# A change to a kernel

A Trainium2 kernel in raw Bass. Each change is traced through the code before it is run; then its result is given, and at the end why.

## The inputs

The reference program's inputs, by name, type and shape:

~~~text
x: float32 [16, 128, 256]
ctx_2048: float32 [16, 128, 256]
L0_xattn_Wq: float32 [512, 256]
L0_xattn_Wk: float32 [256, 64]
L0_xattn_Wv: float32 [256, 64]
L0_xattn_Wsk: float32 [256, 64]
L0_xattn_Wsv: float32 [256, 64]
L0_xattn_Wo: float32 [256, 256]
L0_ffn_w1: float32 [1024, 256]
L0_ffn_w2: float32 [256, 1024]
~~~

## The kernel

This version passes the check below. Parts that the changes do not touch are left out, as marked.

~~~python
from contextlib import ExitStack
import concourse.bass as bass
from concourse import mybir
F32 = mybir.dt.float32
BF16 = mybir.dt.bfloat16
U16 = mybir.dt.uint16
ALU = mybir.AluOpType
ACT = mybir.ActivationFunctionType
AX = mybir.AxisListType
P = 128
HID = 256
H = 32
HK = 8
G = H // HK
D = HID // H
BLK = 32
NI = P // BLK
# ... lines 18 to 21 left out
WIN = WIN_S + WIN_A
NB = 16
NPAIR = NB // 2
DFF = 1024
LN_EPS = 1e-5
Q_EPS = 1e-5
MAGIC = 1.5 * 2.0 ** 23
WINDOW = ((W_SSM, WIN_S + BLK), (BLK, WIN), (0, WIN), (0, WIN))
# ... lines 30 to 32 left out
DATA_ROWS = NCOMB * D
MASK_ROW = 64
SCORE_ROWS = 96
DH = D * HK
# ... lines 37 to 69 left out
    at = MASK_ROW - DATA_ROWS
# ... lines 71 to 78 left out
def xattn_ffn(nc, x_d, ctx_d, wq_d, wk_d, wv_d, wsk_d, wsv_d, wo_d, w1_d, w2_d, qc_d, kc_d, id_d, out_d, v_d):
    with ExitStack() as stack:
        def sb(name, shape, dt=F32):
            return stack.enter_context(nc.sbuf_tensor(name, shape, dt))
        def sem(name):
            return stack.enter_context(nc.semaphore(name))
        def sem2(name):
            return [sem(f"{name}_{i}") for i in range(2)]
        x_all = sb("x_all", [P, NB, HID])
        ctx_in = sb("ctx_in", [P, 2, 2, HID])
        xn = sb("xn", [P, 2, HID])
        act_t = sb("act_t", [P, 4, 2 * P])
# ... lines 91 to 98 stand in the diff
        q_split = sb("q_split", [DH, 3, 2 * NI, G, BLK], BF16)
        q_rest = sb("q_rest", [DH, 2 * NI, G, BLK])
        k_split = sb("k_split", [P, 3, 2, W_SSM + P], BF16)
        k_rest = sb("k_rest", [P, 2, P])
        k_win = sb("k_win", [DH, 3, 2, NI, WIN], BF16)
        q_aug = sb("q_aug", [P, 2, HK, 2, NI, G * BLK], BF16)
        k_aug = sb("k_aug", [P, 2, HK, 2, NI, WIN], BF16)
# ... lines 106 to 110 left out
        probs = sb("probs", [P, 2, 8, 512])
# ... lines 112 to 120 left out
        stats_x1 = sb("stats_x1", [P, NB, 6])
        x1_now = sb("x1_now", [P, HID])
        mv1 = sb("mv1", [P, NB, 2])
        mv2 = sb("mv2", [P, NB, 2])
        rstd1 = sb("rstd1", [P, NB])
        rstd2 = sb("rstd2", [P, NB])
# ... lines 127 to 133 stand in the diff
        bank_pv = psum[:, 4, :]
        bank_tr = psum[:, 5, :]
# ... lines 136 to 162 stand in the diff
        ctx_in_s, qk_moved, v_stored, v_staged, m_moved = map(sem2, ("ctx_loaded", "qk_moved", "v_stored", "v_staged", "m_moved"))
        (wo_zero, wq_ready, wk_ready, ident_ready, const_ready, v_zero, ln1_stats, ln1_rstd, xn_ready,
         act_t_done, act_t_out, q_proj, q_high, q_rest_s, q_parts, k_proj, k_high, k_rest_s, k_parts,
         v_proj, v_out, v_ready, s_done, s_max, nm_step, nm_ready, nm_t_done, nm_t_out, st_done, exp_done,
         pv_done, den_ready, o_ready, wo_done, x1_ready, ln2_stats, ln2_agg, q_mid, k_mid, bn_step, bn2_step, k_low, turn_done, quotient, x1_kept, ones_ready, rows_step) = (sem(n) for n in (
             "wo_zero", "wq_ready", "wk_ready", "ident_ready", "const_ready", "v_zero", "ln1_stats", "ln1_rstd", "xn_ready",
             "act_t_done", "act_t_out", "q_proj", "q_high", "q_rest_s", "q_parts", "k_proj", "k_high", "k_rest_s",
# ... lines 170 to 180 stand in the diff
            if not isinstance(value, int) or value > 0:
                eng.wait_ge(s, value)
        def token_tile(buf, n):
            if isinstance(n, int):
                return buf[:, n, :]
            return buf[:, bass.ds(n, 1), :].rearrange("p o f -> p (o f)")
        def column(buf, n):
            if isinstance(n, int):
                return buf[:, n:n + 1]
            return buf[:, bass.ds(n, 1)]
        def active(it, p, u):
# ... lines 192 to 195 left out
            return J < NPAIR, 0 <= s < NB, 0 <= s - 1 < NB, 0 <= s - 2 < NB
        def run(eng, body, first=1, last=4):
# ... lines 198 to 200 left out
            with eng.Fori(first, last) as it:
                body(it, 0)
                body(it, 1)
# ... lines 204 to 214 stand in the diff
            sp.dma_start(x_all[:, 0:2, :], x_d[0:2].rearrange("b t d -> t b d")).then_inc(x_first, 16)
            sp.dma_start(ctx_in[:, 0], ctx_d[0:2].rearrange("b t d -> t b d")).then_inc(ctx_in_s[0], 16)
            sp.dma_start(wkv_raw[:, 0:2, 0, :], wsk_d.rearrange("(k p) n -> p k n", p=P)).then_inc(wkv_in, 16)
            sp.dma_start(wkv_raw[:, 2:4, 0, :], wk_d.rearrange("(k p) n -> p k n", p=P)).then_inc(wkv_in, 16)
            sp.dma_start(wkv_raw[:, 0:2, 1, :], wsv_d.rearrange("(k p) n -> p k n", p=P)).then_inc(wkv_in, 16)
            sp.dma_start(wkv_raw[:, 2:4, 1, :], wv_d.rearrange("(k p) n -> p k n", p=P)).then_inc(wkv_in, 16)
            sp.dma_start(x_all[:, 2:NB, :], x_d[2:NB].rearrange("b t d -> t b d")).then_inc(x_rest, 16)
# ... lines 222 to 225 left out
            def tables(par, done):
                for b in range(2):
                    sp.dma_start(q_aug[DATA_ROWS:ALL_ROWS, par, :, b].rearrange("p h i q -> p h (i q)").bitcast(U16),
                                 qc_d).then_inc(done, 16)
                sp.dma_start(k_aug[DATA_ROWS:ALL_ROWS, par].rearrange("p h b i w -> p (h b) (i w)").bitcast(U16),
                             kc_d.unsqueeze(1).to_broadcast([CONST_ROWS, 2 * HK, NI * WIN])).then_inc(done, 16)
            tables(0, tab_in)
            def body(it, p):
                J = 2 * it + p
                if not (isinstance(J, int) and J + 1 >= NPAIR):
                    wait(sp, act_t_done, 2 * J)
# ... lines 237 to 242 stand in the diff
                    wait(sp, st_done, 8 * (2 * J - 2))
                    for r in range(NCOMB):
                        sp.dma_start(q_aug[D * r:D * r + D, p].rearrange("d h b i q -> d (h b i q)"),
                                     q_split[:, Q_PART[r]].rearrange("p n g q -> p (n g q)")).then_inc(qk_moved[p], 16)
                    wait(sp, k_parts, J + 1)
                    for r in range(NCOMB):
                        sp.dma_start(k_aug[D * r:D * r + D, p].rearrange("d h b i w -> d (h b i w)"),
# ... lines 250 to 256 left out
                    stage = v_stage[:].rearrange("p l b n -> p l (b n)")
                    for src in range(2):
                        sp.dma_start(stage[64 * src:64 * src + 64, 0:3, :],
                                     v_rows(p, src, [[V_ROW, 2 * BLK], [BLK * V_ROW, NI - 1], [1, V_ROW]])).then_inc(v_staged[p], 16)
                    for half in range(2):
                        part = stage[64 * half:64 * half + 64]
                        sp.dma_start(part[:, 3, :], v_d[p, :, 0:BLK, :]).then_inc(v_staged[p], 16)
# ... lines 264 to 275 stand in the diff
                    n = 2 * it + p
# ... lines 277 to 283 stand in the diff
                wait(pe, xn_ready, 2 * J + b + 1)
                wait(pe, ctx_in_s[p], 16 * (it + 1))
                wait(pe, act_t_out, 2 * J + b)
                wait(pe, nm_t_out, 2 * J - 2)
                for c in range(4):
                    src = ctx_in[:, p, b, :] if c < 2 else xn[:, b, :]
                    mm = pe.transpose(bank_tr[:, c * P:(c + 1) * P], src[:, (c % 2) * P:(c % 2 + 1) * P], ident[:])
                mm.then_inc(act_t_done, 1)
            def project_q(c, J):
# ... lines 293 to 295 left out
                for k in range(4):
                    mm = pe.matmul(bank_q[:, 256 * c:256 * c + 256], wq[:, k, c, :], act_t[:, k, :],
# ... lines 298 to 362 left out
            PIECES = [(0, 0, 1, 0), (0, 1, 2, 0), (0, 2, 3, 0), (0, 3, 1, 1), (1, 0, 2, 1), (1, 1, 3, 1),
                      (1, 2, 0, 2), (1, 3, 2, 3), (1, 3, 3, 4)]
            def values(n, par_v, par_p, b, t, J):
# ... lines 366 to 370 left out
                for c in range(4):
# ... lines 372 to 377 left out
                    mm = pe.matmul(out, sta, mov, start=(n == 0), stop=(n == len(PIECES) - 1), skip_group_check=True,
# ... lines 379 to 381 left out
            def project_out(t, J):
                wait(pe, o_ready, START + t + 1)
                wait(pe, q_rest_s, min(J + 1, NPAIR) if isinstance(J, int) else J + 1)
                wait(pe, x1_ready, START + t)
                for g in range(G):
                    mm = pe.matmul(bank_q[:, 0:HID], o_t[:, g, :], wo[:, g, :], start=(g == 0), stop=(g == G - 1))
                mm.then_inc(wo_done, 1)
            def body(it, p):
                J = 2 * it + p
                for u in range(2):
# ... lines 392 to 397 stand in the diff
                        if k < 8 and has_s:
                            scores(k, s, 1 - p, u)
                        if 1 <= k <= 3 and has_v:
                            for n in range(3 * k - 3, 3 * k):
                                values(n, p, u, u, pv, J)
                        if u == 0 and has_a:
# ... lines 404 to 409 left out
                        if u == 1 and has_a and k == 3:
                            project_v(J)
                        if k >= 4 and has_t:
# ... lines 413 to 455 stand in the diff
                            sta = xq_t[:, n, k, :]
                        else:
                            sta = xq_t[:, bass.ds(n, 1), k, :].rearrange("p o t -> p (o t)")
# ... lines 459 to 487 stand in the diff
            act.dma_start(wq_raw[:], wq_d.rearrange("(k p) n -> p k n", p=P)).then_inc(wq_in, 16)
            act.wait_ge(wo_zero, 1)
# ... lines 490 to 493 left out
            def body(it, p):
# ... lines 495 to 530 left out
                for u in range(2):
                    has_a, has_s, has_t, has_v = active(it, p, u)
                    s = 2 * J - 2 + u
                    for k in range(1, 12):
                        if u == 0 and has_a and k in (1, 2):
                            empty_transposes(k - 1)
                        if u == 0 and has_a and k == 4:
                            high_part_of_q()
                        if u == 0 and has_a and k == 5:
                            high_part_of_k()
                        if u == 1 and has_a and k == 3:
                            v_from_bank()
                        if has_t and k >= 4:
# ... lines 544 to 598 stand in the diff
                nc.gpsimd.tensor_scalar(dst[:, n0:n1], mv[:, n0:n1, 1], LN_EPS, None, ALU.add).then_inc(step, 1)
                pool.wait_ge(step, base)
                nc.gpsimd.tensor_tensor(dst[:, n0:n1], dst[:, n0:n1], neg_half[:, n0:n1], ALU.pow).then_inc(done, 1)
            pool.wait_ge(ln1_stats, 2)
            rstd(rstd1, mv1, 0, 2, bn_step, ln1_rstd, 1)
# ... lines 604 to 609 left out
            for e in range(2):
                for c in range(4):
                    nc.gpsimd.memset(mains[:, :, 2 * c + e, 16 + 8 * e:24 + 8 * e], 1.0)
                for left in range(3):
                    own = lefts[:, :, left, :, 16 + 8 * e:24 + 8 * e]
                    last = nc.gpsimd.tensor_scalar(own, own, 1.0, rows_of[:, left, e:e + 1], ALU.mult, ALU.add)
# ... lines 616 to 623 stand in the diff
                wait(pool, v_staged[K], 96 * (it + (p + 1) // 2))
                wait(pool, pv_done, START + 2 * J - 4)
                for e in range(2):
                    for i in range(3):
                        src = v_stage[:, i].rearrange("p b (c e d) -> p b c e d", c=4, e=2)[:, :, :, e, :]
                        dst = v_main[:, K, :, i].rearrange("p b (c e) m -> p b c e m", e=2)[:, :, :, e, 8 * e:8 * e + 8]
                        nc.gpsimd.tensor_tensor(dst, src, ones[:, 0:64].rearrange("p (b c d) -> p b c d", b=2, c=4), ALU.mult)
                    for left in range(3):
                        src = v_stage[:, 3 + min(left, 1)].rearrange("p b (c e d) -> p b c e d", c=4, e=2)[:, :, :, e, :]
                        last = nc.gpsimd.tensor_scalar(v_left[:, K, :, left, :, 8 * e:8 * e + 8], src,
                                                       rows_of[:, left, e:e + 1], None, ALU.mult)
                last.then_inc(v_ready, 1)
            def body(it, p):
                J = 2 * it + p
                if not isinstance(J, int) or J < NPAIR:
# ... lines 639 to 645 left out
                    nc.gpsimd.tensor_tensor(q_split[:, 2].rearrange("p n g q -> p (n g q)"), flat, mid,
                                            ALU.subtract).then_inc(q_parts, 1)
                    wait(pool, k_rest_s, J + 1)
                    wait(pool, k_parts, J)
                    nc.gpsimd.tensor_tensor(k_split[:, 1, 0, W_SSM:], k_rest[:, 0, :], ones[:], ALU.mult)
                    nc.gpsimd.tensor_scalar(k_split[:, 1, 1, W_SSM:], k_rest[:, 1, :], 1.0, None, ALU.mult).then_inc(k_mid, 1)
# ... lines 652 to 680 stand in the diff
                nc.vector.bn_stats(stats[:], x_all[:, n, :]).then_inc(nm_step, 1)
                dve.wait_ge(nm_step, 2 + n)
                nc.vector.bn_aggr(mv1[:, n, :], stats[:]).then_inc(ln1_stats, 1)
                dve.wait_ge(ln1_stats, n + 1)
# ... lines 685 to 777 left out
            def body(it, p):
                J = 2 * it + p
                for u in range(2):
                    has_a, has_s, has_t, has_v = active(it, p, u)
                    s = 2 * J - 2 + u
# ... lines 783 to 799 stand in the diff
                            rest_of_k(J)
                    if has_s:
# ... lines 802 to 881 stand in the diff
    import numpy as _np
    import concourse.bacc as _bacc
# ... lines 884 to 901 left out
~~~

## The check

Each version is built for the chip and then run in the instruction-level simulator with its race detector on. The run must end, and the outputs must be finite and agree with the reference within bounds. A version can fail by a data race, a semaphore race, a deadlock, NaN or inf, wrong values, a read of memory that it has not written, or a refusal by the build. The simulator fills memory that was never written with NaN and refuses most reads of bytes that still belong to an earlier tile.

## Change 1, to the kernel above

~~~diff
--- before.py
+++ after.py
@@ -91,8 +91,10 @@
         ident = sb("ident", [P, P])
         ident_b = sb("ident_b", [P, P], BF16)
         ones = sb("ones", [P, P])
-        wq_raw = sb("wq_raw", [P, 4, HID])
-        wq = sb("wq", [P, 4, 2, P])
+        magics = sb("magics", [P, 64])
+        wq_both = sb("wq_both", [P, 2, 4, HID])
+        wq_raw = wq_both[:, 0]
+        wq = wq_both[:, 1].rearrange("p k (c m) -> p k c m", c=2)
         wkv_raw = sb("wkv_raw", [P, 4, 2, HK * D])
         wk = sb("wk", [P, 4, HK * D])
         wo = sb("wo", [P, G, HID])
@@ -127,7 +129,10 @@
         small = sb("small", [P, 24])
         rows_of = sb("rows_of", [P, 3, 2])
         neg_half = sb("neg_half", [P, NB])
-        ffn_s = sb("ffn_s", [P, 4, NB])
+        nmr2 = sb("nmr2", [P, NB])
+        w1_t = sb("w1_t", [P, 2, DFF], BF16)
+        w2_t = sb("w2_t", [P, 8, HID], BF16)
+        ffn_s = sb("ffn_s", [P, 5, NB])
         psum = stack.enter_context(nc.psum_tensor("psum", [P, 8, 512], F32))
         bank_s = [psum[:, 0, :], psum[:, 1, :]]
         bank_t = [psum[:, 2, :], psum[:, 3, :]]
@@ -136,27 +141,23 @@
         bank_q = psum[:, 6, :]
         bank_k = psum[:, 7, :]
         bank_tr_b = bank_tr.bitcast(BF16)
-        k0 = k_aug[:, 0].rearrange("p a b c d -> p (a b c d)")
+        pr0 = probs[:, 0].rearrange("p a b -> p (a b)")
+        pr1 = probs[:, 1].rearrange("p a b -> p (a b)")
+        w1_raw = pr0[:, 0:2048]
+        w2_raw = pr0[:, 2048:4096]
+        w1_q = pr1[:, 0:1024].bitcast(BF16).rearrange("p (a d) -> p a d", a=8)
+        w2_q = pr1[:, 1024:2048].bitcast(BF16).rearrange("p (a f) -> p a f", a=2)
+        junk = pr1[:, 2048:4096]
+        xn2 = act_t
+        xq = xn[:].rearrange("p b d -> p (b d)").bitcast(BF16).rearrange("p (n d) -> p n d", n=4)
+        xq_t = wq_both[:].rearrange("p a k d -> p (a k d)").bitcast(BF16).rearrange("p (n k t) -> p n k t", n=NB, k=2)
+        q1 = q_aug[:, 1].rearrange("p a b c d -> p (a b c d)")
         k1 = k_aug[:, 1].rearrange("p a b c d -> p (a b c d)")
-        q0 = q_aug[:, 0].rearrange("p a b c d -> p (a b c d)")
-        q1 = q_aug[:, 1].rearrange("p a b c d -> p (a b c d)")
-        pr = probs[:].rearrange("p a b c -> p (a b c)")
-        w1_raw = k0[:, 0:4096].bitcast(F32)
-        w2_raw = k0[:, 4096:8192].bitcast(F32)
-        w1_t = k0[:, 8192:10240].rearrange("p (k f) -> p k f", k=2)
-        w2_t = pr[:, 7168:8192].bitcast(BF16).rearrange("p (f d) -> p f d", f=8)
-        w_tmp = q0[:, 0:4096].bitcast(F32)
-        w1_q = q0[:, 4096:6144].rearrange("p (a d) -> p a d", a=8)
-        w2_q = q0[:, 6144:8192].rearrange("p (a f) -> p a f", a=2)
-        xn2 = k1[:, 0:8192].bitcast(F32).rearrange("p (n d) -> p n d", n=NB)
-        xq = pr[:, 5120:7168].bitcast(BF16).rearrange("p (n d) -> p n d", n=NB)
         h_act = q1[:, 0:4096].bitcast(F32).rearrange("p (s f) -> p s f", s=2)
         h_rnd = q1[:, 4096:8192].bitcast(F32).rearrange("p (s f) -> p s f", s=2)
-        h_q = pr[:, 0:1024].bitcast(BF16).rearrange("p (s f) -> p s f", s=2)
-        h_t = pr[:, 1024:2048].bitcast(BF16).rearrange("p (s f t) -> p s f t", s=2, f=8)
-        xq_t = pr[:, 2048:4096].bitcast(BF16).rearrange("p (n k t) -> p n k t", n=NB, k=2)
-        y_out = pr[:, 4096:4608].rearrange("p (s d) -> p s d", s=2)
-        junk = pr[:, 0:2048]
+        h_q = k1[:, 0:2048].rearrange("p (s f) -> p s f", s=2)
+        h_t = k1[:, 2048:4096].rearrange("p (s f t) -> p s f t", s=2, f=8)
+        y_out = k1[:, 4096:5120].bitcast(F32).rearrange("p (s d) -> p s d", s=2)
         x_first, x_rest, id_in, tab_in, wq_in, wkv_in, wo_in = (sem(n) for n in (
             "x_first", "x_rest", "id_in", "tab_in", "wq_in", "wkv_in", "wo_in"))
         tab2_in, w12_in = sem("tab2_in"), sem("w12_in")
@@ -170,11 +171,14 @@
              "k_parts", "v_proj", "v_out", "v_ready", "s_done", "s_max", "nm_step", "nm_ready", "nm_t_done", "nm_t_out",
              "st_done", "exp_done", "pv_done", "den_ready", "o_ready", "wo_done", "x1_ready", "ln2_stats", "ln2_agg", "q_mid", "k_mid",
              "bn_step", "bn2_step", "k_low", "turn_done", "quotient", "x1_kept", "ones_ready", "rows_step"))
-        (w_sq, w_sum, w_rms, w_rms2, w_tmp_s, w_quant, w_trans, w_trans_out, ln2_rstd, ln2_step, xq_ready, xq_trans, xq_t_out,
-         h_done, h_gelu, h_max, h_scale_s, h_round, h_quant, h_trans, h_t_out, y_mm, y_ready) = (sem(n) for n in (
-             "w_sq", "w_sum", "w_rms", "w_rms2", "w_tmp_s", "w_quant", "w_trans", "w_trans_out", "ln2_rstd", "ln2_step",
-             "xq_ready", "xq_trans", "xq_t_out", "h_done", "h_gelu", "h_max", "h_scale_s", "h_round", "h_quant",
-             "h_trans", "h_t_out", "y_mm", "y_ready"))
+        (w_sq, w_sum, w_ms, w_rms, w_scale, w1_step, w2_step, w1_quant, w2_quant, w_trans, w_trans_out, ln2_step, ln2_factor,
+         xn2_ready, xq_step, xq_scale, xn2_round, xq_ready, xq_trans, xq_t_out,
+         h_done, h_gelu, h_max, h_floor, h_scale, h_round, h_quant, h_undo, h_trans, h_t_act, h_t_dve, y_mm, y_ready) = (
+             sem(n) for n in (
+                 "w_sq", "w_sum", "w_ms", "w_rms", "w_scale", "w1_step", "w2_step", "w1_quant", "w2_quant", "w_trans",
+                 "w_trans_out", "ln2_step", "ln2_factor", "xn2_ready", "xq_step", "xq_scale", "xn2_round", "xq_ready",
+                 "xq_trans", "xq_t_out", "h_done", "h_gelu", "h_max", "h_floor", "h_scale", "h_round", "h_quant",
+                 "h_undo", "h_trans", "h_t_act", "h_t_dve", "y_mm", "y_ready"))
         y_stored = sem2("y_stored")
         START = 1
         def wait(eng, s, value):
@@ -204,11 +208,31 @@
             for it in range(last, 5):
                 body(it, 0)
                 body(it, 1)
+        def run_ffn(step, extra, eng):
+            for i in range(4):
+                step(i // 2, i % 2)
+                extra(i)
+            with eng.Fori(2, NB // 2) as it:
+                step(it, 0)
+                step(it, 1)
+            for i in range(NB, NB + 3):
+                step(i // 2, i % 2)
+        def tile_of(it, p, lag):
+            n = 2 * it + p - lag
+            if isinstance(n, int) and not 0 <= n < NB:
+                return None
+            return n, (p + lag) % 2, it + (p - lag) // 2
         def q_out(gl, c):
             return bank_q[DH * gl:DH * gl + DH, 2 * P * c:2 * P * c + 2 * P].rearrange("p (n q) -> p n q", q=BLK)
         def key_windows(rows, first, blocks, width):
             a = rows[:, :, first:first + width]
             return bass.AP(tensor=a.tensor, offset=a.offset, ap=[a.ap[0], a.ap[1], [BLK, blocks], [1, width]])
+        def ternary(engine, eng, raw, which, dst, stepped, done):
+            engine.tensor_scalar(raw, raw, small[:, 4 + which:5 + which], MAGIC, ALU.mult, ALU.add).then_inc(stepped, 1)
+            eng.wait_ge(stepped, 1)
+            engine.tensor_scalar(raw, raw, MAGIC - 1.0, MAGIC + 1.0, ALU.max, ALU.min).then_inc(stepped, 1)
+            eng.wait_ge(stepped, 2)
+            engine.tensor_scalar(dst.rearrange("p a d -> p (a d)"), raw, MAGIC, None, ALU.subtract).then_inc(done, 1)
         block = stack.enter_context(nc.Block())
         @block.sync
         def _(sp):
@@ -237,6 +261,10 @@
                     sp.dma_start(ctx_in[:, 1 - p], ctx_d[bass.ds(2 * J + 2, 2)].rearrange("b t d -> t b d")).then_inc(
                         ctx_in_s[1 - p], 16)
                 if isinstance(J, int) and J == 0:
+                    sp.dma_start(w1_raw.rearrange("p (a d) -> p a d", a=8), w1_d.rearrange("(a p) d -> p a d", p=P)).then_inc(
+                        w12_in, 16)
+                    sp.dma_start(w2_raw.rearrange("p (a f) -> p a f", a=2), w2_d.rearrange("(a p) f -> p a f", p=P)).then_inc(
+                        w12_in, 16)
                     tables(1, tab2_in)
                 if not (isinstance(J, int) and J >= NPAIR):
                     wait(sp, q_parts, J + 1)
@@ -264,12 +292,6 @@
                         sp.dma_start(part[:, 4, :],
                                      v_d[p, 0:1, BLK * half:BLK * half + BLK, :].to_broadcast([2, BLK, V_ROW])).then_inc(
                                          v_staged[p], 16)
-                if isinstance(J, int) and J == NPAIR:
-                    sp.wait_ge(st_done, 8 * (NB - 2))
-                    sp.dma_start(w1_raw.rearrange("p (a d) -> p a d", a=8), w1_d.rearrange("(a p) d -> p a d", p=P)).then_inc(
-                        w12_in, 16)
-                    sp.dma_start(w2_raw.rearrange("p (a f) -> p a f", a=2), w2_d.rearrange("(a p) f -> p a f", p=P)).then_inc(
-                        w12_in, 16)
             run(sp, body, 1, 3)
             with sp.Fori(0, NB // 2) as it:
                 for p in range(2):
@@ -277,7 +299,7 @@
                     sp.wait_ge(y_ready, n + 1)
                     sp.dma_start(out_d[bass.ds(n, 1)].rearrange("o t d -> (o t) d"), y_out[:, p, :]).then_inc(y_stored[p], 16)
             for p in range(2):
-                sp.wait_ge(y_stored[p], 16 * (NB // 2))
+                sp.wait_ge(y_stored[p], 16 * (START + NB // 2))
         @block.tensor
         def _(pe):
             def transposes(b, it, p, J):
@@ -392,6 +414,11 @@
                     has_a, has_s, has_t, has_v = active(it, p, u)
                     s = 2 * J - 2 + u
                     t, pv = s - 1, s - 2
+                    at = (J, u) if isinstance(J, int) else None
+                    if at == (1, 1):
+                        transpose_weights()
+                    if at == (NPAIR + 1, 1):
+                        transpose_xq(2)
                     if has_s and u == 0:
                         wait(pe, qk_moved[1 - p], 192 * (it + (p + 1) // 2))
                     for k in range(12):
@@ -413,43 +440,60 @@
                             if k == 4:
                                 wait(pe, m_moved[1 - u], 16 * (J if u == 1 else J - 1))
                             scores_t(k - 4, t, (1 - p) if u == 1 else p, 1 - u)
-                        if k == 8 and has_v:
+                        if at == (NPAIR, 1) and k == 4:
+                            transpose_xq(0)
+                        if at == (NPAIR + 1, 0) and k == 4:
+                            transpose_xq(1)
+                        if k == 6 and has_v:
                             project_out(pv, J)
                     if has_s:
                         maxima(s, J)
+                    if at == (0, 0):
+                        pe.wait_ge(w_sq, 2)
+                        pe.matmul(bank_pv[:, 0:2], ones[:], small[:, 0:2], start=True, stop=True).then_inc(w_sum, 1)
+            def transpose_weights():
+                for m in range(4):
+                    if m < 2:
+                        pe.wait_ge(w2_quant, 1)
+                    else:
+                        pe.wait_ge(w1_quant, 1)
+                    wait(pe, w_trans_out, max(m - 2, 0))
+                    dst = psum[:, 2 + m % 3, :].bitcast(BF16)
+                    for a in range(8):
+                        src = w2_q[:, m, P * a:P * a + P] if m < 2 else w1_q[:, a, P * (m - 2):P * (m - 2) + P]
+                        mm = pe.transpose(dst[:, P * a:P * a + P], src, ident_b[:])
+                    mm.then_inc(w_trans, 1)
+                pe.wait_ge(w_trans_out, 4)
+            def transpose_xq(g):
+                pe.wait_ge(xq_ready, g + 1)
+                pe.wait_ge(v_out, NPAIR)
+                wait(pe, xq_t_out, g)
+                dst = bank_k.bitcast(BF16)
+                for a in range(8):
+                    mm = pe.transpose(dst[:, P * a:P * a + P], xq[:, a // 2, P * (a % 2):P * (a % 2) + P], ident_b[:])
+                mm.then_inc(xq_trans, 1)
             pe.wait_ge(id_in, 16)
             pe.wait_ge(ident_ready, 1)
             pe.wait_ge(wq_ready, 1)
             pe.wait_ge(wk_ready, 1)
-            pe.wait_ge(v_zero, 1)
             def body_guarded(it, p):
                 J = 2 * it + p
                 if isinstance(J, int) and J == 1:
                     pe.wait_ge(tab_in, 48)
                     pe.wait_ge(wo_in, 128)
+                    pe.wait_ge(v_zero, 1)
                 if isinstance(J, int) and J == 1:
                     pe.wait_ge(tab2_in, 48)
                 body(it, p)
             run(pe, body_guarded)
-            pe.wait_ge(w_sq, 2)
-            pe.matmul(bank_k[:, 0:2], ones[:], small[:, 0:2], start=True, stop=True).then_inc(w_sum, 1)
-            for m in range(4):
-                pe.wait_ge(w_quant, 1 if m < 2 else 2)
-                dst = psum[:, m, :].bitcast(BF16)
-                for a in range(8):
-                    src = w1_q[:, a, P * m:P * m + P] if m < 2 else w2_q[:, m - 2, P * a:P * a + P]
-                    mm = pe.transpose(dst[:, P * a:P * a + P], src, ident_b[:])
-                mm.then_inc(w_trans, 1)
-            for m in range(4):
-                pe.wait_ge(xq_ready, m // 2 + 1)
-                dst = psum[:, 4 + m, :].bitcast(BF16)
-                for a in range(8):
-                    mm = pe.transpose(dst[:, P * a:P * a + P], xq[:, 4 * m + a // 2, P * (a % 2):P * (a % 2) + P], ident_b[:])
-                mm.then_inc(xq_trans, 1)
-            pe.wait_ge(w_trans_out, 4)
-            pe.wait_ge(xq_t_out, 4)
+            pe.wait_ge(s_max, 8 * NB)
+            pe.wait_ge(exp_done, 8 * NB)
+            pe.wait_ge(o_ready, START + NB)
+            pe.wait_ge(x1_ready, START + NB)
+            pe.wait_ge(nm_t_out, NB)
             def up(n, slot):
                 wait(pe, h_gelu, n - 1)
+                wait(pe, xq_t_out, n // 4 + 1 if isinstance(n, int) else 4)
                 for half in range(2):
                     for k in range(2):
                         if isinstance(n, int):
@@ -459,29 +503,31 @@
                         mm = pe.matmul(psum[:, 2 * slot + half, :], sta, w1_t[:, k, 512 * half:512 * half + 512],
                                        start=(k == 0), stop=(k == 1))
                 mm.then_inc(h_done, 1)
-            def down(n, slot):
+            def turn(n, slot):
                 wait(pe, h_quant, n + 1)
-                wait(pe, h_t_out, n)
-                dst = psum[:, 4, :].bitcast(BF16)
+                wait(pe, h_t_act, n - 1)
+                wait(pe, h_t_dve, n - 1)
+                dst = psum[:, 4 + slot, :].bitcast(BF16)
                 for f in range(8):
                     mm = pe.transpose(dst[:, P * f:P * f + P], h_q[:, slot, P * f:P * f + P], ident_b[:])
                 mm.then_inc(h_trans, 1)
-                wait(pe, h_t_out, n + 1)
-                wait(pe, y_ready, n)
+            def down(n, slot):
+                wait(pe, h_t_act, n + 1)
+                wait(pe, h_t_dve, n + 1)
+                wait(pe, y_ready, n - 1)
                 for f in range(8):
-                    mm = pe.matmul(psum[:, 6, 0:HID], h_t[:, slot, f, :], w2_t[:, f, :], start=(f == 0), stop=(f == 7))
+                    mm = pe.matmul(psum[:, 6 + slot, 0:HID], h_t[:, slot, f, :], w2_t[:, f, :], start=(f == 0), stop=(f == 7))
                 mm.then_inc(y_mm, 1)
-            def tiles(it):
-                for p in range(2):
-                    down(2 * it + p, p)
-                    up(2 * it + p + 2, p)
-            up(0, 0)
-            up(1, 1)
-            tiles(0)
-            with pe.Fori(1, NB // 2 - 1) as it:
-                tiles(it)
-            down(NB - 2, 0)
-            down(NB - 1, 1)
+            def step(it, p):
+                for lag, stage in ((0, up), (2, turn), (3, down)):
+                    tile = tile_of(it, p, lag)
+                    if tile:
+                        stage(*tile[:2])
+            def extra(i):
+                if i == 3:
+                    transpose_xq(3)
+                    pe.wait_ge(xq_t_out, 4)
+            run_ffn(step, extra, pe)
         @block.scalar
         def _(act):
             act.dma_start(ident[:], id_d).then_inc(id_in, 16)
@@ -544,55 +590,89 @@
                             exponents(k - 4, s - 1, 1 - u)
                     if has_s:
                         max_rows(u, s)
+                    at = (J, u) if isinstance(J, int) else None
+                    if at == (0, 0):
+                        act.wait_ge(w12_in, 32)
+                        nc.scalar.activation(junk, w1_raw, ACT.Square, accum_out=small[:, 0:1]).then_inc(w_sq, 1)
+                        act.wait_ge(w_sq, 1)
+                        nc.scalar.activation(junk, w2_raw, ACT.Square, accum_out=small[:, 1:2]).then_inc(w_sq, 1)
+                    if at == (1, 0):
+                        weights_out()
+                    if at == (NPAIR, 0):
+                        normalise_x1(0)
+                        round_xn2(0)
+                    if at == (NPAIR, 1):
+                        xq_t_from_bank(0)
+                        normalise_x1(1)
+                        round_xn2(1)
+                    if at == (NPAIR + 1, 0):
+                        xq_t_from_bank(1)
+                        normalise_x1(2)
+                        round_xn2(2)
+                    if at == (NPAIR + 1, 1):
+                        xq_t_from_bank(2)
+            def weights_out():
+                for m in range(4):
+                    act.wait_ge(w_trans, m + 1)
+                    src = psum[:, 2 + m % 3, :].bitcast(BF16)
+                    if m < 2:
+                        dst, src = w2_t[:, :, P * m:P * m + P], src.rearrange("p (f d) -> p f d", f=8)
+                    else:
+                        dst = w1_t[:, m - 2, :]
+                    nc.scalar.activation(dst, src, ACT.Copy).then_inc(w_trans_out, 1)
+            def normalise_x1(g):
+                act.wait_ge(ln2_factor, 1 if g < 3 else 2)
+                act.wait_ge(x1_kept, 4 * g + 4)
+                act.wait_ge(v_proj, NPAIR)
+                wait(act, xq_ready, g)
+                for n in range(4 * g, 4 * g + 4):
+                    ins = nc.scalar.activation(xn2[:, n % 4, :], x_all[:, n, :], ACT.Identity, bias=nmr2[:, n:n + 1],
+                                               scale=rstd2[:, n:n + 1])
+                ins.then_inc(xn2_ready, 1)
+            def round_xn2(g):
+                act.wait_ge(xq_scale, g + 1)
+                for n in range(4 * g, 4 * g + 4):
+                    ins = nc.scalar.activation(xn2[:, n % 4, :], xn2[:, n % 4, :], ACT.Identity, bias=magic,
+                                               scale=ffn_s[:, 4, n:n + 1])
+                ins.then_inc(xn2_round, 1)
+            def xq_t_from_bank(g):
+                act.wait_ge(xq_trans, g + 1)
+                nc.scalar.activation(xq_t[:, 4 * g:4 * g + 4].rearrange("p n k t -> p (n k t)"), bank_k.bitcast(BF16),
+                                     ACT.Copy).then_inc(xq_t_out, 1)
+            magic = small[:, 20:21]
             run(act, body)
-            act.wait_ge(w12_in, 32)
-            act.wait_ge(pv_done, START + NB)
-            nc.scalar.activation(junk, w1_raw, ACT.Square, accum_out=small[:, 0:1]).then_inc(w_sq, 1)
-            act.wait_ge(w_sq, 1)
-            nc.scalar.activation(junk, w2_raw, ACT.Square, accum_out=small[:, 1:2]).then_inc(w_sq, 1)
-            act.wait_ge(w_sq, 2)
-            for m in range(4):
-                act.wait_ge(w_trans, m + 1)
-                dst = w1_t[:, m, :] if m < 2 else w2_t[:, :, P * (m - 2):P * (m - 2) + P]
-                src = psum[:, m, :].bitcast(BF16)
-                nc.scalar.activation(dst, src if m < 2 else src.rearrange("p (f d) -> p f d", f=8),
-                                     ACT.Copy).then_inc(w_trans_out, 1)
             def gelu(n, slot):
                 act.wait_ge(h_done, n + 1)
                 wait(act, h_round, n - 1)
                 nc.scalar.activation(h_act[:, slot, :], psum[:, 2 * slot:2 * slot + 2, :].rearrange("p a b -> p (a b)"),
                                      ACT.Gelu, scale=column(ffn_s[:, 1, :], n)).then_inc(h_gelu, 1)
-            def round_and_out(n, slot):
-                act.wait_ge(h_scale_s, n + 1)
-                act.wait_ge(h_gelu, n + 1)
+            def round_h(n, slot):
+                act.wait_ge(h_scale, n + 1)
                 wait(act, h_quant, n - 1)
-                nc.scalar.activation(h_rnd[:, slot, :], h_act[:, slot, :], ACT.Identity, bias=magic[:, 0:1],
+                nc.scalar.activation(h_rnd[:, slot, :], h_act[:, slot, :], ACT.Identity, bias=magic,
                                      scale=column(ffn_s[:, 2, :], n)).then_inc(h_round, 1)
             def transposed_out(n, slot):
                 act.wait_ge(h_trans, n + 1)
                 wait(act, y_mm, n - 1)
-                nc.scalar.activation(h_t[:, slot].rearrange("p f t -> p (f t)"), psum[:, 4, :].bitcast(BF16),
-                                     ACT.Copy).then_inc(h_t_out, 1)
-            magic = small[:, 20:21]
-            act.wait_ge(ln2_rstd, 2)
-            gelu(0, 0)
-            def tiles(it):
-                for p in range(2):
-                    n = 2 * it + p
-                    gelu(n + 1, 1 - p)
-                    round_and_out(n, p)
-                    transposed_out(n, p)
-            tiles(0)
-            with act.Fori(1, NB // 2 - 1) as it:
-                tiles(it)
-            gelu(NB - 1, 1)
-            round_and_out(NB - 2, 0)
-            transposed_out(NB - 2, 0)
-            round_and_out(NB - 1, 1)
-            transposed_out(NB - 1, 1)
+                nc.scalar.activation(h_t[:, slot, 0:4].rearrange("p f t -> p (f t)"),
+                                     psum[:, 4 + slot, 0:256].bitcast(BF16), ACT.Copy).then_inc(h_t_act, 1)
+            def step(it, p):
+                for lag, stage in ((0, gelu), (1, round_h), (2, transposed_out)):
+                    tile = tile_of(it, p, lag)
+                    if tile:
+                        stage(*tile[:2])
+            def extra(i):
+                if i == 0:
+                    normalise_x1(3)
+                if i == 1:
+                    round_xn2(3)
+                if i == 3:
+                    xq_t_from_bank(3)
+            run_ffn(step, extra, act)
         @block.gpsimd
         def _(pool):
             nc.gpsimd.memset(wo[:], 0.0).then_inc(wo_zero, 1)
+            nc.gpsimd.memset(magics[:], MAGIC)
             nc.gpsimd.memset(neg_half[:], -0.5).then_inc(const_ready, 1)
             pool.wait_ge(const_ready, 1)
             def rstd(dst, mv, n0, n1, step, done, base):
@@ -616,8 +696,6 @@
             last.then_inc(v_zero, 1)
             pool.wait_ge(v_zero, 1)
             pool.wait_ge(ones_ready, 1)
-            pool.wait_ge(ln1_stats, NB)
-            rstd(rstd1, mv1, 2, NB, bn_step, ln1_rstd, 2)
             def spread_v(it, p):
                 J = 2 * it + p
                 K = 1 - p
@@ -652,29 +730,47 @@
                     wait(pool, k_mid, J + 1)
                     nc.gpsimd.tensor_tensor(k_split[:, 2, :, W_SSM:], k_rest[:], k_split[:, 1, :, W_SSM:],
                                             ALU.subtract).then_inc(k_low, 1)
+                if isinstance(J, int) and J == 0:
+                    pool.wait_ge(ln1_stats, NB)
+                    rstd(rstd1, mv1, 2, NB, bn_step, ln1_rstd, 2)
+                    pool.wait_ge(w_ms, 1)
+                    nc.gpsimd.tensor_tensor(small[:, 4:6], small[:, 2:4], neg_half[:, 0:2], ALU.pow).then_inc(w_rms, 1)
+                    pool.wait_ge(w_rms, 1)
+                    ternary(nc.gpsimd, pool, w1_raw, 0, w1_q, w1_step, w1_quant)
+                if isinstance(J, int) and J == NPAIR:
+                    ln2_factors(0, 12, 1)
                 if not isinstance(J, int) or 1 <= J <= NPAIR:
                     spread_v(it, p)
+                if isinstance(J, int) and J == NPAIR + 1:
+                    ln2_factors(12, NB, 2)
+            def ln2_factors(n0, n1, done):
+                base = 4 * (done - 1)
+                cols = slice(n0, n1)
+                pool.wait_ge(ln2_agg, done)
+                rstd(rstd2, mv2, n0, n1, ln2_step, ln2_step, base + 1)
+                pool.wait_ge(ln2_step, base + 2)
+                nc.gpsimd.tensor_tensor(nmr2[:, cols], mv2[:, cols, 0], rstd2[:, cols], ALU.mult).then_inc(ln2_step, 1)
+                pool.wait_ge(ln2_step, base + 3)
+                nc.gpsimd.tensor_scalar(nmr2[:, cols], nmr2[:, cols], -1.0, None, ALU.mult).then_inc(ln2_step, 1)
+                pool.wait_ge(ln2_step, base + 4)
+                nc.gpsimd.tensor_scalar(nmr2[:, n0:n0 + 1], nmr2[:, n0:n0 + 1], 1.0, None, ALU.mult).then_inc(ln2_factor, 1)
             run(pool, body)
-            pool.wait_ge(ln2_agg, 1)
-            rstd(rstd2, mv2, 0, NB, bn_step, ln2_rstd, 3)
-            pool.wait_ge(w_rms, 1)
-            nc.gpsimd.tensor_tensor(small[:, 4:6], small[:, 2:4], neg_half[:, 0:2], ALU.pow).then_inc(w_rms2, 1)
-            pool.wait_ge(w_rms2, 1)
-            step = 0
-            for n, (raw, dst) in enumerate(((w1_raw, w1_q), (w2_raw, w2_q))):
-                if n:
-                    pool.wait_ge(w_quant, n)
-                nc.gpsimd.tensor_scalar(w_tmp, raw, small[:, 4 + n:5 + n], MAGIC, ALU.mult, ALU.add).then_inc(w_tmp_s, 1)
-                step += 1
-                pool.wait_ge(w_tmp_s, step)
-                nc.gpsimd.tensor_scalar(w_tmp, w_tmp, MAGIC - 1.0, MAGIC + 1.0, ALU.max, ALU.min).then_inc(w_tmp_s, 1)
-                step += 1
-                pool.wait_ge(w_tmp_s, step)
-                nc.gpsimd.tensor_scalar(dst.rearrange("p a d -> p (a d)"), w_tmp, MAGIC, None, ALU.subtract).then_inc(w_quant, 1)
+            def take_magic(n, slot):
+                wait(pool, h_round, n + 1)
+                wait(pool, h_trans, n - 1)
+                nc.gpsimd.tensor_tensor(h_q[:, slot, 0:64], h_rnd[:, slot, 0:64], magics[:], ALU.subtract)
+                nc.gpsimd.tensor_scalar(h_q[:, slot, 64:], h_rnd[:, slot, 64:], MAGIC, None, ALU.subtract).then_inc(h_quant, 1)
+            def step(it, p):
+                tile = tile_of(it, p, 1)
+                if tile:
+                    take_magic(*tile[:2])
+            run_ffn(step, lambda i: None, pool)
         @block.vector
         def _(dve):
             for n, s in enumerate((pv_done, o_ready, wo_done, x1_ready)):
                 nc.vector.memset(small[:, 20 + n:21 + n], MAGIC).then_inc(s, START)
+            for p in range(2):
+                nc.vector.memset(y_out[:, p, 0:1], 0.0).then_inc(y_stored[p], 16 * START)
             nc.vector.memset(ones[:], 1.0).then_inc(ones_ready, 1)
             nc.vector.memset(k_split[:], 0.0).then_inc(nm_step, 1)
             def ln1_stats_of(n):
@@ -783,17 +879,26 @@
                     if u == 0 and has_a:
                         normalise(0, J)
                         normalise(1, J)
-                    if isinstance(J, int) and J == 0 and u == 0:
-                        dve.wait_ge(x_rest, 16)
-                        for n in range(2, NB):
-                            ln1_stats_of(n)
+                    at = (J, u) if isinstance(J, int) else None
+                    if at == (NPAIR, 0):
+                        ln2_moments(0, 12)
+                    if at == (NPAIR, 1):
+                        floor_of(0)
+                    if at == (NPAIR + 1, 0):
+                        floor_of(1)
+                    if at == (NPAIR + 1, 1):
+                        floor_of(2)
                     for hk in range(8):
                         if has_s:
                             maximum(hk, s)
-                        if hk == 1 and u == 1 and has_a:
+                        if hk == 3 and u == 1 and has_a:
                             windows_of_k(it, p, J)
                         if hk == 3 and has_v:
                             divide(s - 2)
+                        if hk == 1 and at == (NPAIR, 1):
+                            xq_of(0)
+                        if hk == 4 and at == (NPAIR + 1, 0):
+                            xq_of(1)
                         if hk == 5 and u == 0 and has_a:
                             rest_of_q(J)
                         if hk == 7 and u == 0 and has_a:
@@ -802,80 +907,86 @@
                         split_maxima(s, 4 * s + NM0)
                     if has_v:
                         residual(s - 2)
+                    if at == (0, 0):
+                        dve.wait_ge(x_rest, 16)
+                        for n in range(2, NB):
+                            ln1_stats_of(n)
+                        dve.wait_ge(w_sum, 1)
+                        nc.vector.tensor_scalar(small[:, 2:4], bank_pv[:, 0:2], 1.0 / (DFF * HID), Q_EPS, ALU.mult,
+                                                ALU.max).then_inc(w_ms, 1)
+                    if at == (0, 1):
+                        dve.wait_ge(w_rms, 1)
+                        ternary(nc.vector, dve, w2_raw, 1, w2_q, w2_step, w2_quant)
+                        nc.vector.reciprocal(small[:, 6:8], small[:, 4:6]).then_inc(w_scale, 1)
+                    if at == (NPAIR + 1, 1):
+                        ln2_moments(12, NB)
+            def ln2_moments(n0, n1):
+                dve.wait_ge(ln2_stats, n1)
+                for n in range(n0, n1):
+                    last = nc.vector.bn_aggr(mv2[:, n, :], stats_x1[:, n, :])
+                last.then_inc(ln2_agg, 1)
+            def floor_of(g):
+                n = slice(4 * g, 4 * g + 4)
+                dve.wait_ge(xn2_ready, g + 1)
+                dve.wait_ge(w_scale, 1)
+                nc.vector.tensor_reduce(ffn_s[:, 0, n], xn2[:], AX.X, ALU.max, apply_absolute_value=True).then_inc(xq_step, 1)
+                dve.wait_ge(xq_step, 2 * g + 1)
+                nc.vector.tensor_scalar(ffn_s[:, 0, n], ffn_s[:, 0, n], Q_EPS, 1.0 / 127.0, ALU.max, ALU.mult).then_inc(
+                    xq_step, 1)
+                dve.wait_ge(xq_step, 2 * g + 2)
+                nc.vector.tensor_scalar(ffn_s[:, 1, n], ffn_s[:, 0, n], small[:, 6:7], None, ALU.mult)
+                nc.vector.reciprocal(ffn_s[:, 4, n], ffn_s[:, 0, n]).then_inc(xq_scale, 1)
+            def xq_of(g):
+                dve.wait_ge(xn2_round, g + 1)
+                wait(dve, xq_trans, g)
+                nc.vector.tensor_scalar(xq[:].rearrange("p n d -> p (n d)"), xn2[:].rearrange("p n d -> p (n d)"), MAGIC,
+                                        None, ALU.subtract).then_inc(xq_ready, 1)
             run(dve, body)
-            dve.wait_ge(ln2_stats, NB)
-            for n in range(NB):
-                last = nc.vector.bn_aggr(mv2[:, n, :], stats_x1[:, n, :])
-            last.then_inc(ln2_agg, 1)
-            dve.wait_ge(x1_kept, NB)
-            dve.wait_ge(w_sum, 1)
-            nc.vector.tensor_scalar(small[:, 2:4], bank_k[:, 0:2], 1.0 / (DFF * HID), Q_EPS, ALU.mult, ALU.max).then_inc(
-                w_rms, 1)
-            dve.wait_ge(ln2_rstd, 1)
-            dve.wait_ge(ln2_agg, 1)
-            step = 0
-            def chained(ins):
-                nonlocal step
-                step += 1
-                ins.then_inc(ln2_step, 1)
-                dve.wait_ge(ln2_step, step)
-            for half in range(2):
-                n = slice(8 * half, 8 * half + 8)
-                wide = [P, 8, HID]
-                mean, factor = mv2[:, n, 0:1].to_broadcast(wide), rstd2[:, n].unsqueeze(2).to_broadcast(wide)
-                chained(nc.vector.tensor_tensor(xn2[:, n, :], x_all[:, n, :], mean, ALU.subtract))
-                chained(nc.vector.tensor_tensor(xn2[:, n, :], xn2[:, n, :], factor, ALU.mult))
-                chained(nc.vector.tensor_reduce(ffn_s[:, 0, n], xn2[:, n, :], AX.X, ALU.max, apply_absolute_value=True))
-                chained(nc.vector.tensor_scalar(ffn_s[:, 0, n], ffn_s[:, 0, n], Q_EPS, None, ALU.max))
-                chained(nc.vector.reciprocal(ffn_s[:, 3, n], ffn_s[:, 0, n]))
-                chained(nc.vector.tensor_scalar(ffn_s[:, 3, n], ffn_s[:, 3, n], 127.0, None, ALU.mult))
-                chained(nc.vector.tensor_tensor(xn2[:, n, :], xn2[:, n, :], ffn_s[:, 3, n].unsqueeze(2).to_broadcast(wide),
-                                                ALU.mult))
-                nc.vector.tensor_scalar(xq[:, n, :], xn2[:, n, :], MAGIC, MAGIC, ALU.add, ALU.subtract).then_inc(xq_ready, 1)
-            dve.wait_ge(w_rms2, 1)
-            chained(nc.vector.reciprocal(small[:, 6:8], small[:, 4:6]))
-            chained(nc.vector.tensor_scalar(small[:, 16:18], small[:, 6:8], 1.0 / 127.0, None, ALU.mult))
-            nc.vector.tensor_scalar(ffn_s[:, 1, :], ffn_s[:, 0, :], small[:, 16:17], None, ALU.mult).then_inc(ln2_rstd, 1)
-            for m in range(4):
-                dve.wait_ge(xq_trans, m + 1)
-                nc.vector.tensor_copy(xq_t[:, 4 * m:4 * m + 4].rearrange("p n k t -> p (n k t)"),
-                                      psum[:, 4 + m, :].bitcast(BF16)).then_inc(xq_t_out, 1)
+            def largest(n, slot):
+                wait(dve, h_gelu, n + 1)
+                nc.vector.tensor_reduce(column(ffn_s[:, 0, :], n), h_act[:, slot, :], AX.X, ALU.max,
+                                        apply_absolute_value=True).then_inc(h_max, 1)
+            def transposed_out(n, slot):
+                wait(dve, h_trans, n + 1)
+                wait(dve, y_mm, n - 1)
+                nc.vector.tensor_copy(h_t[:, slot, 4:8].rearrange("p f t -> p (f t)"),
+                                      psum[:, 4 + slot, 256:512].bitcast(BF16)).then_inc(h_t_dve, 1)
             def scale_of(n, slot):
-                wait(dve, h_gelu, n + 1)
                 am = column(ffn_s[:, 0, :], n)
-                nc.vector.tensor_reduce(am, h_act[:, slot, :], AX.X, ALU.max, apply_absolute_value=True).then_inc(h_max, 1)
-                wait(dve, h_max, 4 * n + 1)
-                nc.vector.tensor_scalar(am, am, Q_EPS, None, ALU.max).then_inc(h_max, 1)
-                wait(dve, h_max, 4 * n + 2)
-                nc.vector.reciprocal(column(ffn_s[:, 2, :], n), am).then_inc(h_max, 1)
-                nc.vector.tensor_scalar(column(ffn_s[:, 3, :], n), am, small[:, 17:18], None, ALU.mult).then_inc(h_max, 1)
-                wait(dve, h_max, 4 * n + 4)
-                nc.vector.tensor_scalar(column(ffn_s[:, 2, :], n), column(ffn_s[:, 2, :], n), 127.0, None,
-                                        ALU.mult).then_inc(h_scale_s, 1)
-            def quantise(n, slot):
-                wait(dve, h_round, n + 1)
-                wait(dve, h_trans, n - 1)
-                nc.vector.tensor_scalar(h_q[:, slot, :], h_rnd[:, slot, :], MAGIC, None, ALU.subtract).then_inc(h_quant, 1)
-            def finish(n, slot, it):
+                wait(dve, h_max, n + 1)
+                nc.vector.tensor_scalar(am, am, Q_EPS, 1.0 / 127.0, ALU.max, ALU.mult).then_inc(h_floor, 1)
+                wait(dve, h_floor, n + 1)
+                nc.vector.reciprocal(column(ffn_s[:, 2, :], n), am).then_inc(h_scale, 1)
+            def finish(n, slot, earlier):
                 wait(dve, y_mm, n + 1)
-                wait(dve, h_max, 4 * n + 4)
-                wait(dve, y_stored[slot], 16 * it)
-                nc.vector.scalar_tensor_tensor(out=y_out[:, slot, :], in0=psum[:, 6, 0:HID], scalar=column(ffn_s[:, 3, :], n),
-                                               in1=token_tile(x_all, n), op0=ALU.mult, op1=ALU.add).then_inc(y_ready, 1)
-            scale_of(0, 0)
-            def tiles(it):
-                for p in range(2):
-                    n = 2 * it + p
-                    scale_of(n + 1, 1 - p)
-                    quantise(n, p)
-                    finish(n, p, it)
-            tiles(0)
-            with dve.Fori(1, NB // 2 - 1) as it:
-                tiles(it)
-            scale_of(NB - 1, 1)
-            for p in range(2):
-                quantise(NB - 2 + p, p)
-                finish(NB - 2 + p, p, NB // 2 - 1)
+                wait(dve, h_undo, n + 1)
+                wait(dve, y_stored[slot], 16 * (START + earlier))
+                nc.vector.scalar_tensor_tensor(out=y_out[:, slot, :], in0=psum[:, 6 + slot, 0:HID],
+                                               scalar=column(ffn_s[:, 3, :], n), in1=token_tile(x_all, n), op0=ALU.mult,
+                                               op1=ALU.add).then_inc(y_ready, 1)
+            def step(it, p):
+                tile = tile_of(it, p, 0)
+                if tile:
+                    largest(*tile[:2])
+                before = tile_of(it, p, 2)
+                if before:
+                    transposed_out(*before[:2])
+                if tile:
+                    scale_of(*tile[:2])
+                last = tile_of(it, p, 3)
+                if last:
+                    finish(*last)
+                if tile:
+                    undo_scale(*tile[:2])
+            def undo_scale(n, slot):
+                nc.vector.tensor_scalar(column(ffn_s[:, 3, :], n), column(ffn_s[:, 0, :], n), small[:, 7:8], None,
+                                        ALU.mult).then_inc(h_undo, 1)
+            def extra(i):
+                if i == 0:
+                    floor_of(3)
+                if i == 2:
+                    xq_of(3)
+            run_ffn(step, extra, dve)
 _INS = ["x", "ctx_2048", "L0_xattn_Wq", "L0_xattn_Wk", "L0_xattn_Wv", "L0_xattn_Wsk", "L0_xattn_Wsv", "L0_xattn_Wo",
         "L0_ffn_w1", "L0_ffn_w2"]
 def kernel(**inputs):
~~~

### Trace

1. Hunks in order.
- 91: `magics` is new, and `wq_raw`/`wq` become halves of `wq_both`.
- 127: adds `nmr2`, `w1_t`, `w2_t` and a fifth row of `ffn_s`.
- 136: raw weights move to `probs[:, 0]`, ternary weights and `junk` to `probs[:, 1]`, `xn2` to `act_t`, `xq` to `xn`, `xq_t` to `wq_both`, and h buffers and `y_out` to `q1`/`k1`.
- 170: new semaphore names.
- 204: `run_ffn`, `tile_of` and `ternary`.
- 237, 264: weight loads move to J = 0.
- 277: the last `y_stored` wait gains START.
- 392–459: PE gains `transpose_weights`, `transpose_xq` and `turn`.
- 544: ACT gains weight squares, `normalise_x1`, `round_xn2` and `xq_t_from_bank`.
- 616, 652: Pool gains `ternary`, `ln2_factors` and `take_magic`.
- 783, 802: DVE gains `ln2_moments`, `floor_of`, `xq_of` and the pipelined FFN.

2. Weights at J = 0. SP loads both raws and brings `w12_in` to 32. ACT waits `w12_in, 32` at the end of (0,0) and raises `w_sq` to 2. PE waits `w_sq, 2` and writes `bank_pv[:, 0:2]`. DVE waits `w_sum, 1`, reads it and raises `w_ms`. Pool computes the power and raises `w_rms`. Could this chain form a cycle? DVE does `ln1_stats_of` for 2..15 before its `w_sum` wait, which supplies Pool's `ln1_stats, NB`. Pool quantises w1, and DVE quantises w2 at (0,1). The printed waits point one way.

3. Does the quantised data overwrite a live `junk`? `w1_q` takes floats 0..1023 of `pr1`, `w2_q` takes 1024..2047, and `junk` starts at 2048. They are disjoint. `ternary` waits for `stepped` 1 and then 2, so each same-engine read follows its producer's completion.

4. Weight transposes at PE (1,1): m = 0..3 use banks 2, 3, 4 and 2. Before m = 3, `w_trans_out` must be 1, so ACT has emptied bank 2. ACT's `weights_out` ends (1,0), before ACT's own (1,1) exponents replace probs. PE then waits `w_trans_out, 4`, which keeps score writes out of banks 2 and 3 until those reads end. This handoff is closed.

5. New operands: Pool's `ternary` and `take_magic` touch SBUF only. DVE's `scalar_tensor_tensor` has one PSUM tensor input, `psum[:, 6 + slot, 0:HID]`, while `x_all` is in SBUF, within the one-PSUM-input limit. ACT reads `psum[:, 4 + slot, 0:256]` and DVE reads 256:512 of the same bank. The Trainium skill's PSUM page says two engines reading one bank × quadrant at the same time collide. ACT waits `h_trans, n + 1` and so does DVE, with no order between the two reads. That is a possible B, reached in the FFN only.

6. `y_out` is `k1[:, 4096:5120]`. DVE's opening `memset(y_out[:, p, 0:1], 0.0)` touches all partitions, including the constant rows that `tables(1, tab2_in)` writes by DMA. Which line orders the two? The memset raises `y_stored`, and the printed SP code does not wait on it before the tables. SP lines 222 to 225 are left out, so an order there cannot be ruled out. On the printed lines this is a second possible B: the memset stands at the head of DVE's stream, while the table DMA stands behind many loads.

7. FFN input pipeline, group by group. With NPAIR = 8 the last bodies have integer J: J = 8 is it = 4, p = 0, and J = 9 is it = 4, p = 1. `at` is therefore a tuple there on PE, ACT and DVE. The stages per group g are: `normalise_x1(g)` → `floor_of(g)` → `round_xn2(g)` → `xq_of(g)` → `transpose_xq(g)` → `xq_t_from_bank(g)`.

8. Group 0. ACT at (8,0) normalises, after Pool's `ln2_factor` 1 from DVE's `ln2_moments(0, 12)`. DVE at (8,1) does `floor_of(0)`, and at hk = 1 `xq_of(0)`, making `xq_ready` 1. PE at (8,1), k = 4, does `transpose_xq(0)`. ACT at (8,1) empties it.

9. Group 1. ACT at (8,1) does `normalise_x1(1)`, whose `xq_ready, 1` is met. DVE at (9,0) does `floor_of(1)` and at hk = 4 `xq_of(1)`, making `xq_ready` 2. PE at (9,0), k = 4, transposes, and ACT at (9,0) empties.

10. Group 2. ACT at (9,0) does `normalise_x1(2)` (`xq_ready, 2` met) and then `round_xn2(2)`, which waits `xq_scale, 3`. DVE at (9,1) does `floor_of(2)` and makes it 3. PE at (9,1) calls `transpose_xq(2)` first and waits `xq_ready, 3`. Who makes it 3? The hk loop is printed whole: `if hk == 1 and at == (NPAIR, 1): xq_of(0)` and `if hk == 4 and at == (NPAIR + 1, 0): xq_of(1)`. No line calls `xq_of(2)`. After the loop, (9,1) has only `residual(15)` and `ln2_moments(12, NB)`. The remaining call is `xq_of(3)` in `extra(2)`. Lines 685 to 777 are untouched and predate `xq_of`.

11. Can `xq_of(3)` supply the third increment in time? DVE after `run` goes to `run_ffn`. Step 0 is `largest(0, 0)`, which waits `h_gelu, 1`. ACT's gelu(0) waits `h_done, 1`, and PE's `up(0)` stands after the body in which PE waits. PE has not passed `transpose_xq(2)`, so `h_done` stays 0. DVE never reaches `extra(2)`, nor even `extra(0)`.

12. ACT, the other path: at (9,1) it ends with `xq_t_from_bank(2)`, waiting `xq_trans, 3`, which PE raises only after `xq_ready, 3`. Later `normalise_x1(3)` would also need `xq_ready, 3`. `xq_ready` is raised nowhere but in `xq_of`, so it stays at 2. DVE may also halt sooner in (9,1), since PE's remaining work there is queued behind the same wait.

13. Remaining places. Pool: `ln2_factors(12, NB, 2)` starts from base 4; `ln2_step` totals four per call (two in `rstd`, two after), matching `base + 4`. The `y_stored` counts are 16 from the memset plus 16 × 8 from the stores, matching `16 * (START + NB // 2)`. Neither count supplies the missing increment.

14. Weighing. The missing group-2 `xq_of` leaves PE, ACT and DVE waiting on one another, on every schedule. The unordered reads of step 5 lie beyond that point and are not reached. The `y_out` memset against the table DMA comes earlier in time but rests on partly hidden code. The certain fault ranks first: the run is expected to stop in a deadlock, with PE at `xq_ready >= 3`.

Verdict before the run: it deadlocks (chance of passing: 2 in 100).

### Result

The version failed with a data race.

~~~text
RaceCondition: Single-core race (core 0)
WRITE(k_aug) without proper synchronization with prior op WRITE(k_aug) which is DVE instruction #5, but this WRITE is only synchronized with DVE instructions through #0. The current op is SDMA packets on HWDGE queue of SP (qSPDynamicHW) engines 0,1,2 (#15 on engine 0).
Prior Instruction I-2893 : DVE Memset out=[dt.float32@k_aug_set+7168:[[10240, 128], [1, 1]]] mode=Const constant=0  update:S[y_stored_0]+=16
Current Instruction I-67 :  SP DMACopy out=[dt.uint16@k_aug_set+993280:[[20480, 51], [640, 16], [1, 640]]] in=[dt.uint16@in_k_const_dram_set:[[640, 51], [0, 16], [1, 640]]] queue=qSPDynamicHW mode=Copy oob_is_err=True cce_op=AluOpType.bypass single_packet=False ant_dge_precooked=True  update:S[tab2_in]+=16
~~~

## Trying a fix

Step 6 found this fault: `y_out` starts at float 7168 of `k_aug`, where DVE's opening memset, instruction #5, is unordered against I-67, the `k_aug` DMA of `tables(1, tab2_in)`. The seed needs another target. Step 10's missing `xq_of(2)` is mended too.

~~~diff
--- before.py
+++ after.py
@@ -771,5 +771,5 @@
                 nc.vector.memset(small[:, 20 + n:21 + n], MAGIC).then_inc(s, START)
             for p in range(2):
-                nc.vector.memset(y_out[:, p, 0:1], 0.0).then_inc(y_stored[p], 16 * START)
+                nc.vector.memset(ffn_s[:, 3, p:p + 1], 0.0).then_inc(y_stored[p], 16 * START)
             nc.vector.memset(ones[:], 1.0).then_inc(ones_ready, 1)
             nc.vector.memset(k_split[:], 0.0).then_inc(nm_step, 1)
@@ -898,4 +898,6 @@
                         if hk == 1 and at == (NPAIR, 1):
                             xq_of(0)
+                        if hk == 1 and at == (NPAIR + 1, 1):
+                            xq_of(2)
                         if hk == 4 and at == (NPAIR + 1, 0):
                             xq_of(1)
~~~

The seed now writes two `ffn_s` columns that no DMA touches and that DVE itself rewrites much later in `undo_scale`; the `y_stored` counts stay. `xq_of(2)` at hk = 1 stands before `divide(15)`, whose values PE computes only after `transpose_xq(2)`, so no cycle forms. It needs `xn2_round` 3 and `xq_trans` 2, both raised from (9,0). The FFN that was never reached, with its new aliases, remains the main risk. Chance of passing: 72 in 100.

The patched version failed with a data race.

~~~text
PsumBankConflict: PSUM bank conflict (core 0): Activation READ(psum) and the earlier DVE READ(psum) both use PSUM bank 4, partitions 0-31, and nothing orders them: the earlier instruction is DVE instruction #679 and engine Activation is only synchronized with DVE instructions through #676. Two engines may not access one 2048-byte PSUM bank within the same 32-partition quadrant at the same time, reads included and whether or not their bytes overlap (here partitions 0-127 on DVE and 0-127 on Activation): the bank is one single-ported RAM per partition and the hardware does not arbitrate. On trn2 the NEFF runs to completion and NRT reports TRAINIUM_NC_ERROR_TYPE_PSUM_COLLISION (NRT_EXEC_COMPLETED_WITH_ERR, code 1004), a colliding read can return corrupted data and a colliding Activation or DVE write is mostly dropped; measured for every pairing of a PE write, an Activation read or write and a DVE read or write in one block, clean across quadrants and across banks. Order the two with a semaphore wait, or put them on different banks. (neuron-cc's scheduler fences such pairs, in a pass con
~~~

### A second try, on top of the first

The first fault is gone, and the run also got past `transpose_xq(2)` into the FFN, where another one that they hid now shows. The message (cut at its end) names an Activation read and DVE's read #679 of PSUM bank 4, with Activation synchronized only through #676. These are the two `transposed_out` functions: ACT reads `psum[:, 4 + slot, 0:256]` and DVE reads `256:512` of the same bank on all partitions. Both wait only for `h_trans` n + 1, so both may start when `turn` ends. The change set this off by splitting one evacuation between two engines; step 5 named it. A repair can order the two reads for each tile, in banks 4 and 5 alike. ACT can wait for `h_t_dve` n + 1: DVE raises it after `largest`, which needs only the `gelu` that ACT issued earlier in the step. The next write, in `turn`, already waits for both counts.

~~~diff
--- before.py
+++ after.py
@@ -654,4 +654,5 @@
             def transposed_out(n, slot):
                 act.wait_ge(h_trans, n + 1)
+                act.wait_ge(h_t_dve, n + 1)
                 wait(act, y_mm, n - 1)
                 nc.scalar.activation(h_t[:, slot, 0:4].rearrange("p f t -> p (f t)"),
~~~

Each ACT read of bank 4 or 5 now follows DVE's read of the same tile. No cycle forms: in step i DVE's `transposed_out` of tile i - 2 needs `h_trans` and ACT's `gelu(i)`, both earlier than ACT's new wait, and later `h_t_dve` increments follow the counted ones on DVE. The extras keep their order. Banks 6 and 7 are read by DVE alone once `xq_t_out` is 4. What remains is a fault in the later FFN steps. Chance of passing: 85 in 100.

The patched version passed the check.

The pass confirms all three mends together; none was run alone, and the patched version was not run on a chip. It cures the race, the missing `xq_of(2)` and the shared reads of banks 4 and 5, and holds each of those ACT reads until DVE has read the same tile's bank. Try 2's "Both wait only for `h_trans` n + 1" is false: both also wait for `y_mm`, n - 1, which does not order them.

## Why change 1 failed

The deciding rule, two overlapping writes need an ordering, is the checker's, in the message; a skill page also calls unsynchronised concurrent access to the same memory a real hazard. Before the change `y_out` lay in `probs` and had no such memset. At J = 0 `wait(sp, act_t_done, 2 * J)` emits nothing.

The second run's rule is one engine at a time per PSUM bank and quadrant, reads included. The old kernel had ACT alone empty bank 4 of the h transposes in the FFN, in its `transposed_out`.

On a chip, a zero landing after the DMA would spoil a constant. DVE's early place makes the other order likely, but nothing enforces it (not run), so harm is unclear.

The trace in hindsight. Step 6 found the exact pair and called it only possible; step 14 then ranked it below the deadlock because it "rests on partly hidden code". The false weighing was to let the few hidden SP lines outweigh a visible overlap with no printed order, and to rank a later fault first because it looked certain. The detector asks for ordering, and both writes sit at the start of the run, while the blocked `xq_ready >= 3` wait comes at J = 9.

Step 6 named the shared rows but left the columns uncounted; the table DMA fills every column of `k1` in rows `DATA_ROWS:ALL_ROWS`, so it includes the column that the memset writes.

Steps 10 to 12 hold by the printed lines: no `xq_of(2)` is called. The first try added that call together with the new memset target, so no run shows the deadlock by itself. Step 5's same-bank ACT and DVE reads were a real fault: the second run reported them once the FFN was reached, and the patched version orders them.

To carry over. When a write is added, even one that only carries a semaphore increment, resolve the aliases of its target and check it against every other access to the same bytes, DMAs included; here the unordered pair at the start was reported before the run could reach the missing increment near the end.
